# A change to a kernel

A Trainium2 kernel in raw Bass. Each change is traced through the code before it is run; then its result is given, and at the end why.

## The inputs

The reference program's inputs, by name, type and shape:

~~~text
x: float32 [128, 512]
src: int32 [2176]
dst: int32 [2176]
L0_gnn_W: float32 [8, 512, 64]
L0_gnn_a: float32 [8, 128, 1]
L0_ffn_r_w1: float32 [512, 128]
L0_ffn_r_b1: float32 [128]
L0_ffn_r_w2: float32 [128, 3]
L0_ffn_r_b2: float32 [3]
L0_ffn_wq0: float32 [512, 512]
L0_ffn_wk0: float32 [512, 512]
L0_ffn_wv0: float32 [512, 512]
L0_ffn_wo0: float32 [512, 512]
L0_ffn_wq1: float32 [512, 512]
L0_ffn_wk1: float32 [512, 256]
L0_ffn_wv1: float32 [512, 256]
L0_ffn_wo1: float32 [512, 512]
L0_ffn_wq2: float32 [512, 512]
L0_ffn_wk2: float32 [512, 64]
L0_ffn_wv2: float32 [512, 64]
L0_ffn_wo2: float32 [512, 512]
L1_gnn_norm1_g: float32 [512]
L1_gnn_norm1_b: float32 [512]
L1_gnn_norm2_g: float32 [512]
L1_gnn_norm2_b: float32 [512]
L1_gnn_W_conv: float32 [512, 512]
L1_gnn_b_conv: float32 [512]
L1_gnn_Wq: float32 [512, 512]
L1_gnn_Wk: float32 [512, 512]
L1_gnn_Wv: float32 [512, 512]
L1_gnn_Wo: float32 [512, 512]
L1_gnn_proj: float32 [256, 64]
L1_ffn_w_q: float32 [512, 512]
L1_ffn_keys: float32 [8, 256, 2, 32]
L1_ffn_weight_down_embed: float32 [2048, 512]
L1_ffn_weight_up_embed: float32 [2048, 512]
L2_gnn_virt_h: float32 [1, 512]
L2_gnn_virt_edge_index: int32 [2, 1]
L2_gnn_Wq: float32 [512, 512]
L2_gnn_Wk: float32 [512, 512]
L2_gnn_Wv: float32 [512, 512]
L2_gnn_bn_gamma: float32 [512]
L2_gnn_bn_beta: float32 [512]
L2_ffn_gate_Wk: float32 [512, 512]
L2_ffn_gate_bk: float32 [512]
L2_ffn_expert_queries: float32 [8, 512]
L2_ffn_Wqkv: float32 [8, 1536, 512]
L2_ffn_bqkv: float32 [8, 1536]
L2_ffn_Wo: float32 [8, 512, 512]
L2_ffn_bo: float32 [8, 512]
L2_ffn_g1: float32 [8, 512]
L2_ffn_be1: float32 [8, 512]
L2_ffn_W1: float32 [8, 64, 512]
L2_ffn_bf1: float32 [8, 64]
L2_ffn_W2: float32 [8, 512, 64]
L2_ffn_bf2: float32 [8, 512]
L2_ffn_g2: float32 [8, 512]
L2_ffn_be2: float32 [8, 512]
L3_gnn_W1: float32 [512, 512]
L3_gnn_b1: float32 [512]
L3_gnn_W2: float32 [512, 512]
L3_gnn_b2: float32 [512]
L3_gnn_W3: float32 [512, 512]
L3_gnn_b3: float32 [512]
L3_ffn_router_w: float32 [512, 8]
L3_ffn_router_b: float32 [8]
L3_ffn_Wi: float32 [8, 512, 2048]
L3_ffn_Wh: float32 [8, 512, 2048]
L3_ffn_b: float32 [8, 2048]
L3_ffn_Wo: float32 [8, 512, 512]
L3_ffn_bo: float32 [8, 512]
~~~

## The kernel

This version passes the check below. Parts that the changes do not touch are left out, as marked.

~~~python
from contextlib import ExitStack
import concourse.bass as bass
from concourse import mybir
F32 = mybir.dt.float32
BF16 = mybir.dt.bfloat16
I32 = mybir.dt.int32
U32 = mybir.dt.uint32
ALU = mybir.AluOpType
ACT = mybir.ActivationFunctionType
AX = mybir.AxisListType
P = 128
D = 512
CH = D // P
H = 8
DH = D // H
# ... lines 16 to 21 stand in the diff
KV_BANKS = (0, 1, 2, 6)
# ... lines 23 to 28 left out
E = 8
# ... lines 30 to 94 left out
LSTM_RANKS = (None, (0,), (3, 4), (2,), (5, 6), (1,))
# ... lines 96 to 123 left out
def build(nc, A, out):
    ctx = ExitStack()
    signals = {}
    def sig(name):
        name = STEP_BASE.get(name, (name, 0))[0]
        if name not in signals:
            signals[name] = ctx.enter_context(nc.semaphore(name))
        return signals[name]
    def at(name, value):
        return sig(name), STEP_BASE.get(name, (name, 0))[1] + value
    with ctx:
        def sb(name, shape, dt=F32):
            return ctx.enter_context(nc.sbuf_tensor(name, shape, dt))
        ps = ctx.enter_context(nc.psum_tensor("ps", [P, 8, 512], F32))
# ... lines 138 to 156 left out
        router_w = sb("router_w", [P, CH, E])
        router_b = sb("router_b", [P, E])
# ... lines 159 to 161 left out
        ident = sb("ident", [P, P])
        iota_i = sb("iota_i", [P, P], I32)
        iota_f = sb("iota_f", [P, P])
        minus_half = sb("minus_half", [P, CH])
        ones = sb("ones", [P, P])
# ... lines 167 to 183 left out
        y_t = sb("y_t", [P, CH, P])
# ... lines 185 to 193 left out
        t1 = sb("t1", [P, D])
# ... lines 195 to 200 left out
        ln_st = sb("ln_st", [P, 9])
        half_st = sb("half_st", [P, 15])
        part_st = sb("part_st", [P, 27])
        ln_mv = sb("ln_mv", [P, 2])
        ln_rstd = sb("ln_rstd", [P, 1])
# ... lines 206 to 233 left out
        gate8 = sb("gate8", [P, E])
        gated = sb("gated", [P, E])
# ... lines 236 to 238 left out
        gated_t = sb("gated_t", [E, P])
# ... lines 240 to 257 left out
        def matrix(name, n=D):
            return slot(name)[:, 0:CH * n].rearrange("p (c n) -> p c n", c=CH)
# ... lines 260 to 278 left out
        upper = big[:, 10 * P:11 * P]
        base8, keys8, top8, sp8, picked8, halfgate, oh0, oh1, mask8, slot2 = (
# ... lines 281 to 309 left out
        def _(sp):
# ... lines 311 to 375 left out
            sp.dma_start(router_b[:], A["router_b"].broadcast_to([P, E])).then_inc(sig("late_params_landed"), 16)
            load_l2_rows(0, 0)
            load_dense(DENSE[SLOTS])
            sp.wait_ge(*at("residual_summed", 2))
# ... lines 380 to 470 left out
            sp.wait_ge(*at("x_updated", 6))
# ... lines 472 to 524 left out
            sp.wait_ge(*at("x_updated", SUBLAYERS))
# ... lines 526 to 528 left out
        def _(pool):
            pool.memset(ident[:], 0.0).then_inc(sig("pool_cleared"), 1)
            pool.memset(gat_r[:], 0.0).then_inc(sig("pool_cleared"), 1)
            pool.memset(minus_half[:], -0.5).then_inc(sig("const_ready"), 1)
            pool.memset(ones[:], 1.0).then_inc(sig("const_ready"), 1)
# ... lines 534 to 545 left out
            def layer_norm_rstd(k):
                pool.wait_ge(*at("ln_var_ready", k + 1))
                pool.tensor_tensor(ln_rstd[:], ln_mv[:, 1:2], minus_half[:, 0:1], ALU.pow).then_inc(sig("ln_rstd_ready"), 1)
# ... lines 549 to 583 left out
            for k in range(2):
                pool.tensor_scalar(row_slots[:, k * P:(k + 1) * P], iota_f[:], float(k * P), None, ALU.add) \
                    .then_inc(sig("lstm_tables_ready"), 1)
            pool.affine_select(out=upper, in_=ones[:], compare_op=ALU.is_gt, fill=0.0, base=0,
# ... lines 588 to 596 left out
                    .then_inc(sig("l2_residual_ready"), 1)
# ... lines 598 to 604 stand in the diff
            residual_rows(1, 16)
# ... lines 606 to 621 left out
            pool.wait_ge(*at("x_updated", 6))
            for first, end in BIAS_SPANS:
                pool.memset(bias_spans[:, first:end], float(first)).then_inc(sig("lstm_tables_ready"), 1)
            layer_norm_rstd(7)
        @block.scalar
        def _(act):
            for tile, name in ((src_i[:], "src"), (dst_i[:], "dst")):
# ... lines 629 to 639 stand in the diff
                    for g in range(4):
# ... lines 641 to 645 left out
            for half in range(2):
                act.wait_ge(*at("gat_ht_projected", half + 1))
                nc.scalar.copy(qk_t[:, 2 * half:2 * half + 2, :].rearrange("p c n -> p (c n)"), ps[:, half, 0:2 * P]) \
# ... lines 649 to 655 left out
            nc.scalar.copy(prob_t[:, 4:8, :].rearrange("p h n -> p (h n)"), bank(6)).then_inc(sig("gat_prob_t_ready1"), 1)
# ... lines 657 to 666 left out
            for m in range(CH):
                nc.scalar.copy(gqa_wk[:, m].rearrange("p c n -> p (c n)"),
# ... lines 669 to 671 left out
            nc.scalar.copy(qk_t[:, 0:CH, :].rearrange("p c n -> p (c n)"), bank(0)).then_inc(sig("gqa_q_ready"), 1)
            exps("gqa_max_ready", "gqa_exps_ready", 0, DH ** -0.5)
            act.wait_ge(*at("gqa_prob_transposed", 2))
# ... lines 675 to 680 stand in the diff
            act.wait_ge(*at("perf_blocks_cleared", 1))
            act.wait_ge(*at("perf_qk_transposed", 1))
            for w in (1, 0):
                nc.scalar.copy(*perf_block(w, 0)).then_inc(sig("perf_t_ready_act"), 1)
            act.wait_ge(*at("perf_v_projected", 1))
            act.wait_ge(*at("v_cleared", 1))
            for a in range(2):
                r = slice(DH * a, DH * a + DH)
                last = nc.scalar.copy(pair_v[r, :, a, 0:DH],
# ... lines 690 to 699 left out
            nc.scalar.copy(ctxv[:], bank(3)).then_inc(sig("conv_h_ready"), 1)
            act.wait_ge(*at("perf_kv_done", 1))
            for k in (1, 3):
                nc.scalar.copy(kv_sb[:, k, :], ps[:, KV_BANKS[k], 0:4 * (DH + 1)]).then_inc(sig("perf_kv_ready_act"), 1)
            act.wait_ge(*at("perf_q_transposed", 1))
            nc.scalar.copy(prob_t[:, 4:8, :].rearrange("p h n -> p (h n)"), bank(5)).then_inc(sig("perf_q_t_ready1"), 1)
# ... lines 706 to 708 left out
                                            bias=cols[:, BCONV, c:c + 1])
# ... lines 710 to 715 stand in the diff
                .then_inc(sig("peer_q_rest_ready"), 1)
# ... lines 717 to 721 left out
            def diagonal(k):
# ... lines 723 to 725 left out
                nc.scalar.mul(x1_t[:, 1, :], ident[:], pickinv[:, 2 * k + 1:2 * k + 2]).then_inc(sig("peer_diag_ready1"), 1)
            for h in range(H):
                act.wait_ge(*at("peer_pick_step", PICK_STEPS * h + 1))
                nc.scalar.mul(negbest[:, h % 4:h % 4 + 1], best[:, h % 4, 0:1], -1.0).then_inc(sig("peer_negbest_ready"), 1)
# ... lines 730 to 734 left out
                if h == 3:
                    act.wait_ge(*at("gate_folded", 1))
                    nc.scalar.copy(ctxv[0:E, :], ps[0:E, 0, :]).then_inc(sig("gate_fold_ready"), 1)
                if h == 5:
# ... lines 739 to 744 stand in the diff
            for a in range(2):
                act.wait_ge(*at("exph_clipped", a + 1))
                nc.scalar.activation(prob[:, 4 * a:4 * a + 4, :], prob[:, 4 * a:4 * a + 4, :], ACT.Exp,
# ... lines 748 to 753 stand in the diff
                                 accum_out=small[:, 1:2]).then_inc(sig("gate_exp_ready"), 1)
# ... lines 755 to 760 left out
            def pair_q_copies(t):
                g = L2_PAIRS[t]
                act.wait_ge(*at(f"l2_gathered{g}", 1))
                nc.scalar.copy(z_t[:].rearrange("p c n -> p (c n)"), bank(0)).then_inc(sig(f"l2_gathered_t{g}"), 1)
                act.wait_ge(*at("l2_q_projected", t + 1))
                nc.scalar.copy(ctxv[:], bank(0)).then_inc(sig(f"l2_q_rows_ready{g}"), 1)
            def prob_t_copy(t):
                act.wait_ge(*at("l2_prob_transposed", t * 2 + 2))
                nc.scalar.copy(prob_t[:, 4:8, :].rearrange("p h n -> p (h n)"), bank(6)).then_inc(sig("l2_prob_t_ready1"), 1)
            def step_attended(t, b):
                act.wait_ge(*at("l2_attended", t + 1))
                nc.scalar.copy(ctx_t[:].rearrange("p c n -> p (c n)"), bank(b)).then_inc(sig("l2_ctx_t_ready"), 1)
# ... lines 773 to 775 left out
            def step_hidden(t, experts):
                act.wait_ge(*at("l2_x1_transposed", t + 1))
                nc.scalar.copy(x1_t[:].rearrange("p c n -> p (c n)"), bank(7)).then_inc(sig("l2_x1_t_ready"), 1)
# ... lines 779 to 838 left out
            for k in range(3):
                act.wait_ge(*at("gcn_h_projected", 2 * k + 1))
                nc.scalar.copy(ctxv[:, 0:D // 2], ps[:, 0, 0:D // 2]).then_inc(sig("gcn_h_ready0"), 1)
                if k < 2:
                    act.wait_ge(*at("gcn_mixed", 2 * k + 1))
                    for c in range(2):
# ... lines 845 to 850 stand in the diff
            gate_tiles = (prob[:, 0:4, :], prob[:, 4:8, :], prob_t[:, 0:4, :])
            def dense_gate(n, j, e):
                bias, scale, first = ((lstm_hb, 0.5, 0), (lstm_b, 1.0, 8), (lstm_hb, 0.5, 12))[j]
# ... lines 854 to 856 left out
                for c in range(CH):
                    last = nc.scalar.activation(gate_tiles[j][:, c, :], ps[:, j, c * P:(c + 1) * P], ACT.Tanh,
                                                bias=bias[:, bass.ds(e * 16 + (first + c), 1)], scale=scale)
# ... lines 860 to 870 left out
            def gathered_copy(n):
                act.wait_ge(*at("l3_gathered", routed_before(n) + 1))
                nc.scalar.copy(gathered_t[n].rearrange("p c n -> p (c n)"), bank(5)).then_inc(sig("l3_gathered_t_ready"), 1)
            def routed_h_copy(n):
                act.wait_ge(*at("l3_h_transposed", routed_before(n) + 1))
                nc.scalar.copy(h_t[n % 2][:].rearrange("p c n -> p (c n)"), bank(6)).then_inc(sig("l3_h_t_ready"), 1)
# ... lines 877 to 882 left out
            first = expert_of_rank(LSTM_RANKS[1][0])
# ... lines 884 to 907 left out
        def _(pe):
            def weights(name):
                pe.wait_ge(*at(f"dense_landed{DENSE.index(name) % SLOTS}", landed[name]))
            def keep_clock(b, times=8):
                for _ in range(times):
# ... lines 913 to 932 stand in the diff
            def scores(done):
                for g in range(4):
                    for a in range(2):
                        r = slice(DH * a, DH * a + DH)
# ... lines 937 to 940 left out
            def transpose_half(ready, done, n, a, b):
                pe.wait_ge(*at(ready, n * 2 + (a + 1)))
                for g in range(4):
                    last = pe.transpose(ps[:, b, g * P:(g + 1) * P], prob[:, 4 * a + g, :], ident[:])
# ... lines 945 to 954 left out
            def residual_first(banks, updated):
                pe.wait_ge(*at("x_updated", updated))
                for half, b in enumerate(banks):
                    pe.matmul(ps[:, b, 0:D // 2], ident[:], x[:, half * D // 2:(half + 1) * D // 2], start=True, stop=False)
            def residual_project(banks, in_t, w, chunks):
                for half, b in enumerate(banks):
# ... lines 961 to 963 left out
                    last.then_inc(sig("residual_summed"), 1)
            def residual_quarters(banks, updated):
                pe.wait_ge(*at("x_updated", updated))
                for c, b in enumerate(banks):
                    pe.matmul(ps[:, b, 0:P], ident[:], x[:, c * P:(c + 1) * P], start=True, stop=False)
            def residual_transposed(banks, first):
                for c, b in enumerate(banks):
                    pe.wait_ge(*at("bn_out_ready", first + c + 1))
                    pe.matmul(ps[:, b, 0:P], z_t[:, c, :], ident[:], start=False, stop=True) \
                        .then_inc(sig("residual_summed"), 1)
            def transpose_rows(b, rows):
                for c in range(CH):
                    last = pe.transpose(ps[:, b, c * P:(c + 1) * P], rows[:, c * P:(c + 1) * P], ident[:])
                return last
# ... lines 978 to 990 stand in the diff
# ... lines 991 to 1026 left out
            for c in range(CH):
                if c == 0:
                    pe.wait_ge(*at("route_rows_ready", 1))
                    pe.wait_ge(*at("ln_rstd_ready", 2))
                last = pe.matmul(ps[:, 2, c:c + 1], t1[:, c * P:(c + 1) * P], ln_rstd[:], start=True, stop=True)
# ... lines 1032 to 1040 left out
            pe.matmul(ps[0:1, 2, 16:19], r_hcol[:], r_w2[:], start=True, stop=True).then_inc(sig("route_logits_summed"), 1)
# ... lines 1042 to 1048 stand in the diff
                    for c in range(CH):
                        last = pe.matmul(ps[:, b, m * P:(m + 1) * P], w[:, m, c, :], y_t[:, c, :],
# ... lines 1051 to 1054 left out
            pe.transpose(ps[:, 6, 0:P], mean_ds[:], ident[:])
            pe.transpose(ps[:, 6, P:2 * P], gcn_ds[:], ident[:]).then_inc(sig("adjacency_transposed"), 1)
            project_copied(1, gqa_wk, "gqa_wk_copied").then_inc(sig("gqa_k_projected"), 1)
            pe.wait_ge(*at("gqa_wv_landed", 16))
            project_term(2, y_t, gqa_wv, 0)
# ... lines 1060 to 1062 left out
            for c in range(1, CH):
                last = project_term(2, y_t, gqa_wv, c)
# ... lines 1065 to 1073 left out
            pe.wait_ge(*at("gqa_wo_landed", 16))
# ... lines 1075 to 1085 stand in the diff
            last.then_inc(sig("perf_qk_projected"), 1)
            pe.wait_ge(*at("perf_rows_ready", 1))
            weights("perf_wv")
            project_term(1, x1_t, matrix("perf_wv"), 0)
            project_term(1, x1_t, matrix("perf_wv"), 1)
            pe.wait_ge(*at("perf_qk_ready", 1))
            transpose_rows(3, ctxv).then_inc(sig("perf_qk_transposed"), 1)
            project_term(1, x1_t, matrix("perf_wv"), 2)
            project_term(1, x1_t, matrix("perf_wv"), 3).then_inc(sig("perf_v_projected"), 1)
# ... lines 1095 to 1114 left out
            pe.transpose(ps[0:4, 2, P:2 * P], small[:, 4:8], ident[:]).then_inc(sig("perf_kmax_transposed"), 1)
# ... lines 1116 to 1120 left out
            project_term(3, z_t, matrix("conv"), 3).then_inc(sig("conv_h_projected"), 1)
# ... lines 1122 to 1155 left out
            for a in range(2):
                r = slice(DH * a, DH * a + DH)
                for g in range(4):
                    last = pe.matmul(ps[r, a, g * PERF_N:(g + 1) * PERF_N], ctxv[r, g * DH:(g + 1) * DH], ident[r, r],
# ... lines 1160 to 1165 left out
            for half in range(2):
                project_t(3 + 2 * half, x1_t, matrix("perf_wo"), chunks=2, first=2 * half) \
                    .then_inc(sig("perf_o_projected"), 1)
            residual_quarters((0, 1, 2, 4), 2)
            keep_clock(6, times=12)
# ... lines 1171 to 1180 stand in the diff
            for r in range(4):
                rows = slice(32 * r, 32 * r + 32)
# ... lines 1183 to 1223 left out
            for m in range(2):
                pe.wait_ge(*at("peer_weights_ready", m + 1))
                for half in range(2):
                    last = pe.matmul(ps[:, half, 0:D // 2], z_t[:, m, :], peer_up[:, m, half * D // 2:(half + 1) * D // 2],
                                     start=False, stop=(m == 1))
                    if m:
# ... lines 1230 to 1239 stand in the diff
            project_term(2, y_t, matrix("exph_wv"), 0)
            pe.wait_ge(*at("exph_q_ready", 1))
            pe.wait_ge(*at("exph_k_ready", 1))
            for a in range(2):
                r = slice(DH * a, DH * a + DH)
# ... lines 1245 to 1248 left out
            for c in range(1, CH):
                last = project_term(2, y_t, matrix("exph_wv"), c)
# ... lines 1251 to 1262 left out
            keep_clock(7, times=12)
# ... lines 1264 to 1270 stand in the diff
            def on_halves(b, in_t, w, columns=slice(0, D), started=False):
                for c in range(CH):
                    for r, w_of in zip(token_half, w):
                        last = pe.matmul(ps[r, b, 0:columns.stop - columns.start], in_t[:, c, r], w_of[:, c, columns],
                                         start=(c == 0 and not started), stop=(c == CH - 1))
                return last
            def expert_q(t, parts):
                p = L2_STEPS[t][0]
                l2_landed("q", p)
                for m in parts:
                    for c in range(CH):
                        last = pe.matmul(ps[:, 0, m * P:(m + 1) * P], l2_w("q", p)[:, c, m * P:(m + 1) * P],
                                         y_t[:, c, :], start=(c == 0), stop=(c == CH - 1))
# ... lines 1284 to 1408 left out
            def beside_pair(t):
                first, second = L2_STEPS[t + 2]
# ... lines 1411 to 1413 left out
                expert_k(first, range(CH))
# ... lines 1415 to 1422 left out
                step_v(t + 1)
# ... lines 1424 to 1429 stand in the diff
            expert_k(0, (0, 1))
            pe.wait_ge(*at("l2_mask_ready", 1))
            pe.wait_ge(*at("lstm_tables_ready", ROUTE_TABLES))
            pe.matmul(ps[:, 5, 8:16], ones[:], mask8, start=True, stop=True)
            pe.matmul(ps[:, 5, 16:24], upper, mask8, start=True, stop=True).then_inc(sig("l2_counted"), 1)
# ... lines 1435 to 1452 left out
            pe.transpose(ps[0:E, 1, 2 * P:3 * P], gated[:], ident[:]).then_inc(sig("l2_gates_turned"), 1)
# ... lines 1454 to 1461 left out
            pe.matmul(bank(2), gated_t[:], be2[:], start=True, stop=False)
# ... lines 1463 to 1469 left out
            keep_clock(1, times=2)
# ... lines 1471 to 1482 stand in the diff
                                         matrix(f"gcn_w{k + 1}")[:, c, half * D // 2:(half + 1) * D // 2],
# ... lines 1484 to 1488 left out
                for half in range(2):
# ... lines 1490 to 1497 left out
                                         start=False, stop=True)
# ... lines 1499 to 1505 stand in the diff
                    pe.wait_ge(*at("l3_gate_ready", 3 * (n - 1) + j + 1))
# ... lines 1507 to 1509 left out
            def routed_biases(n):
# ... lines 1511 to 1514 left out
                for j in range(3):
                    r = slice(32 * j, 32 * j + E)
# ... lines 1517 to 1551 left out
            def lstm_out(n, chunks=range(CH)):
# ... lines 1553 to 1560 left out
                if LSTM_STEPS[n] == DENSE_STEP:
                    for c in chunks:
# ... lines 1563 to 1565 left out
                if CH - 1 in chunks:
                    last.then_inc(sig("l3_o_projected"), 1)
            def lstm_scatter(n):
# ... lines 1569 to 1571 left out
                pe.wait_ge(*at("l3_expert_added", n + 1))
# ... lines 1573 to 1579 stand in the diff
                for m in chunks:
                    for c in range(CH):
                        last = pe.matmul(ps[:, 0, m * P:(m + 1) * P], l3_w(0, 0)[0][:, c, m * P:(m + 1) * P], y_t[:, c, :],
                                         start=(c == 0), stop=(c == CH - 1))
                return last
# ... lines 1585 to 1596 stand in the diff
            lstm_gates(1)
# ... lines 1598 to 1601 left out
            for k in range(2):
                last = pe.transpose(ps[:, 6, k * P:(k + 1) * P], scatter_rows[:, k * P:(k + 1) * P], ident[:])
# ... lines 1604 to 1618 left out
            lstm_out(5, (3,))
# ... lines 1620 to 1665 stand in the diff
                    dve.bn_stats(bn_st[:, c, 0:6], in_t[:, c, :])
            def batch_norm(k, in_t, gamma, beta):
                settle()
                for c in range(CH):
                    last = dve.bn_aggr(bn_mv[:, c, :], bn_st[:, c, :])
# ... lines 1671 to 1701 left out
            for stats in (ln_st[:, 6:8], half_st[:, 12:14], part_st[:, 24:26], bn_st[:, :, 6:8]):
                dve.memset(stats, 0.0)
            for stats in (ln_st[:, 8:9], half_st[:, 14:15], part_st[:, 26:27]):
                dve.memset(stats, D * EPS)
            dve.memset(bn_st[:, :, 8:9], P * EPS)
            settle()
# ... lines 1708 to 1713 stand in the diff
            dve.tensor_copy(dst_f[:], dst_i[:])
            dve.tensor_copy(iota_f[:], iota_i[:])
            settle()
            for hot, ends in ((src_hot, src_f), (dst_hot, dst_f)):
                dve.tensor_tensor(hot,
                                  iota_f[:].unsqueeze(1).broadcast_to([P, EDGES_PER_PARTITION, P]),
# ... lines 1720 to 1761 left out
            dve.scalar_tensor_tensor(x[:], t1[:], small[:, 2:3], x[:], ALU.mult, ALU.add).then_inc(sig("x_updated"), 1)
# ... lines 1763 to 1814 left out
            settle()
# ... lines 1816 to 1823 stand in the diff
            node_statistics(y_t)
            batch_norm(0, y_t, N1G, N1B)
# ... lines 1826 to 1867 left out
            halves = [slice(DH * a, DH * a + DH) for a in range(2)]
# ... lines 1869 to 1876 left out
            for a, r in enumerate(halves):
# ... lines 1878 to 1883 left out
            for half in range(2):
                dve.wait_ge(*at("perf_o_projected", half + 1))
                dve.tensor_tensor(ctx_t[:, 2 * half:2 * half + 2, :], ctx_t[:, 2 * half:2 * half + 2, :],
# ... lines 1887 to 1893 stand in the diff
            def searched(h, n):
# ... lines 1895 to 1941 left out
            def weight_sums(first, end):
                dve.wait_ge(*at("peer_pick_step", PICK_STEPS * end))
                dve.reciprocal(pickinv[:, first:end], picksum[:, first:end]).then_inc(sig("peer_inv_ready"), 1)
# ... lines 1945 to 1949 left out
            dve.tensor_scalar(x1_t[:, 1, :], ident[:], pickinv[:, H - 1:H], None, ALU.mult) \
                .then_inc(sig("peer_diag_ready1"), 1)
            dve.wait_ge(*at("peer_gelu_ready", 1))
            for m in range(2):
# ... lines 1954 to 1960 stand in the diff
            clip = 5.0 * DH ** 0.5
# ... lines 1962 to 1965 left out
            for a in range(2):
                s = slice(4 * a, 4 * a + 4)
# ... lines 1968 to 1981 left out
            dve.wait_ge(*at("exph_h_transposed", 1))
# ... lines 1983 to 1989 stand in the diff
                dve.max_index(gidx[:], gtop[:], gate8[:])
# ... lines 1991 to 2017 left out
            def aggregate(stats):
                settle()
                dve.bn_aggr(ln_mv[:], stats).then_inc(sig("l2_var_ready"), 1)
# ... lines 2021 to 2056 left out
            def add_expert(t, e):
# ... lines 2058 to 2060 left out
                dve.scalar_tensor_tensor(x[:] if t == LAST else acc[:], t1[:], rg[:], acc[:], ALU.mult, ALU.add) \
                    .then_inc(sig("x_updated" if t == LAST else "l2_expert_added"), 1)
            def keep_pair(t):
                second_norm(t)
                settle()
                dve.tensor_scalar(pair_rows[L2_PAIRS[t]], t1[:], ln_rstd[:], None, ALU.mult).then_inc(sig("l2_expert_added"), 1)
# ... lines 2067 to 2076 left out
            def slots_of_tokens(earlier):
                dve.tensor_tensor(sp8, sp8, earlier, ALU.add)
                settle()
                dve.tensor_tensor(oh0, oh0, sp8, ALU.mult)
                dve.tensor_tensor(oh1, oh1, sp8, ALU.mult)
                settle()
                dve.tensor_reduce(slot2[:, 0:1], oh0, AX.X, ALU.add)
                dve.tensor_reduce(slot2[:, 1:2], oh1, AX.X, ALU.add)
# ... lines 2085 to 2102 left out
            dve.tensor_tensor(mask8, oh0, oh1, ALU.add).then_inc(sig("l2_mask_ready"), 1)
# ... lines 2104 to 2111 left out
            dve.max_index(l2_order[:], top8, keys8).then_inc(sig("l2_order_ready"), 1)
# ... lines 2113 to 2174 left out
            dve.tensor_copy(gated_t[:], ps[0:E, 1, 2 * P:3 * P])
# ... lines 2176 to 2180 left out
            dve.wait_ge(*at("l2_mixed", 1))
# ... lines 2182 to 2187 stand in the diff
            for k in range(3):
                dve.wait_ge(*at("gcn_h_projected", 2 * k + 2))
                dve.tensor_copy(ctxv[:, D // 2:], ps[:, 2, 0:D // 2]).then_inc(sig("gcn_h_ready1"), 1)
                if k < 2:
                    dve.wait_ge(*at("gcn_mixed", 2 * k + 2))
                    for c in range(2):
# ... lines 2194 to 2204 stand in the diff
            dve.tensor_scalar(oh1, iota_f[:, 0:E], gidxf[:, 1:2], None, ALU.is_equal)
            settle()
# ... lines 2207 to 2213 stand in the diff
            dve.max_index(order[:], top8, keys8).then_inc(sig("router_order_ready"), 1)
# ... lines 2215 to 2221 stand in the diff
            dve.tensor_scalar(small[:, 8:16], iota_f[:, 0:E], gidxf[:, 1:2], gate8[:, 1:2], ALU.is_equal, ALU.mult)
            settle()
            dve.reciprocal(small[:, 4:5], small[:, 4:5])
            dve.tensor_tensor(gated[:], gated[:], small[:, 8:16], ALU.add)
            settle()
            dve.tensor_scalar(halfgate[:, 0:2], gate8[:, 0:2], small[:, 4:5], 0.5, ALU.mult, ALU.mult)
            dve.tensor_scalar(gated[:], gated[:], small[:, 4:5], None, ALU.mult).then_inc(sig("lstm_gated_ready"), 1)
            settle()
            dve.tensor_scalar(gate8[:], gated[:], 0.5, None, ALU.mult)
# ... lines 2231 to 2251 left out
                dve.tensor_copy(routed_out[n], bank(3 + n % 2)).then_inc(sig("l3_expert_added"), 1)
# ... lines 2253 to 2259 stand in the diff
            dve.tensor_scalar(scatter_rows, row_slots, slot2[:, 0:1], halfgate[:, 0:1], ALU.is_equal, ALU.mult)
# ... lines 2261 to 2266 left out
            for j in range(3):
                r = slice(32 * j, 32 * j + E)
                dve.tensor_tensor(base_by_expert[r], base_by_expert[r], ident[r, r], ALU.mult)
# ... lines 2270 to 2276 left out
            first = expert_of_rank(LSTM_RANKS[1][0])
# ... lines 2278 to 2281 left out
            lstm_add(0, gate8[:, 0:1]).then_inc(sig("l3_expert_added"), 1)
# ... lines 2283 to 2286 left out
            lstm_add(1, gate8[:, bass.ds(first, 1)]).then_inc(sig("l3_expert_added"), 1)
# ... lines 2288 to 2292 left out
            lstm_add(3, gate8[:, bass.ds(third, 1)]).then_inc(sig("l3_expert_added"), 1)
# ... lines 2294 to 2299 left out
            lstm_add(5, gate8[:, bass.ds(second, 1)]).then_inc(sig("x_updated"), 1)
# ... lines 2301 to 2379 left out
~~~

## The check

Each version is built for the chip and then run in the instruction-level simulator with its race detector on. The run must end, and the outputs must be finite and agree with the reference within bounds. A version can fail by a data race, a semaphore race, a deadlock, NaN or inf, wrong values, a read of memory that it has not written, or a refusal by the build. The simulator fills memory that was never written with NaN and refuses most reads of bytes that still belong to an earlier tile.

## Change 1, to the kernel above

~~~diff
--- before.py
+++ after.py
@@ -16,6 +16,8 @@
 EDGES_PER_PARTITION = 2176 // P
 EPS = 1e-5
 SUBLAYERS = 8
+NORMS_OF_ROWS = tuple(range(SUBLAYERS))
+SPLIT_NORMS = tuple(k for k in NORMS_OF_ROWS if k != 1)
 PERF_N = 64
 PERF_M = 256
 PERF_EPS = 1e-6
@@ -598,7 +600,8 @@
             def inner_norms(t, first):
                 pool.wait_ge(*at("l2_var_ready", t * 2 + first))
                 pool.tensor_tensor(ln_rstd[:], ln_mv[:, 1:2], minus_half[:, 0:1], ALU.pow).then_inc(sig("l2_rstd_ready"), 1)
-            pool.wait_ge(*at("y_ready", 12))
+            pool.wait_ge(*at("y_ready0", 6))
+            pool.wait_ge(*at("y_ready1", 6))
             residual_rows(0, 16)
             inner_norms(0, 1)
             pool.wait_ge(*at("l2_prob_ready", 4))
@@ -629,11 +632,23 @@
                 act.dma_start(tile, A[name]).then_inc(sig("edges_landed"), 16)
             act.preload_act_table(ACT.Exp)
             def layer_norm_t(k):
-                for half in range(2):
-                    act.wait_ge(*at("y_transposed", 2 * k + half + 1))
-                    last = nc.scalar.copy(y_t[:, 2 * half:2 * half + 2, :].rearrange("p c n -> p (c n)"),
-                                          ps[:, 7 - half, 0:2 * P])
-                last.then_inc(sig("y_t_ready"), 1)
+                n = NORMS_OF_ROWS.index(k) + 1
+                if k in SPLIT_NORMS:
+                    act.wait_ge(*at("y_centred", SPLIT_NORMS.index(k) + 1))
+                    act.wait_ge(*at("ln_rstd_ready", k + 1))
+                    nc.scalar.mul(y[:, D // 2:], y[:, D // 2:], ln_rstd[:]).then_inc(sig("y_ready1"), 1)
+                for half in range(1 if k in SPLIT_NORMS else 2):
+                    act.wait_ge(*at(f"y_transposed{half}", n))
+                    nc.scalar.copy(y_t[:, 2 * half:2 * half + 2, :].rearrange("p c n -> p (c n)"), ps[:, 7 - half, 0:2 * P]) \
+                        .then_inc(sig(f"y_t_ready{half}"), 1)
+            def residual_copies(summed, parts, halves):
+                for half, src in enumerate(halves):
+                    act.wait_ge(*at("residual_summed", summed + parts * (half + 1) // 2))
+                    out_half = x[:, half * D // 2:(half + 1) * D // 2]
+                    last = nc.scalar.copy(out_half if parts == 2 else out_half.rearrange("p (b n) -> p b n", b=2), src)
+                last.then_inc(sig("x_updated"), 1)
+            def residual_halves(banks):
+                return [ps[:, b, 0:D // 2] for b in banks]
             def exps(scores_max, done, n, scale, halves=range(2)):
                 for a in halves:
                     act.wait_ge(*at(scores_max, n * 2 + (a + 1)))
@@ -675,6 +690,7 @@
             nc.scalar.copy(prob_t[:, 4:8, :].rearrange("p h n -> p (h n)"), bank(7)).then_inc(sig("gqa_prob_t_ready1"), 1)
             act.wait_ge(*at("gqa_attended", 1))
             nc.scalar.copy(ctx_t[:].rearrange("p c n -> p (c n)"), bank(4)).then_inc(sig("gqa_ctx_t_ready"), 1)
+            residual_copies(0, 2, residual_halves((2, 3)))
             layer_norm_t(2)
             act.wait_ge(*at("perf_qk_projected", 1))
             nc.scalar.mul(ctxv[:], bank(0), DH ** -0.25).then_inc(sig("perf_qk_ready"), 1)
@@ -710,6 +726,7 @@
             last.then_inc(sig("conv_t_ready"), 1)
             act.wait_ge(*at("perf_ctx_transposed", 1))
             ctx_half(nc.scalar.copy, 1).then_inc(sig("perf_ctx_t_ready1"), 1)
+            residual_copies(2, 4, [ps[:, 0:2, 0:P], ps[:, 2:5:2, 0:P]])
             layer_norm_t(3)
             act.wait_ge(*at("peer_q_projected", 2))
             nc.scalar.mul(qk_t[:, 2:4, :].rearrange("p c n -> p (c n)"), ps[:, 5, 0:2 * P], (1.0 + EPS) ** -0.5) \
@@ -739,6 +756,7 @@
                     act.wait_ge(*at("gate_fold_transposed", 1))
                     nc.scalar.copy(gate_m[:].rearrange("p c e -> p (c e)"), ps[:, 0, 0:(CH + 1) * E]) \
                         .then_inc(sig("gate_m_ready"), 1)
+            residual_copies(6, 2, residual_halves((0, 1)))
             layer_norm_t(4)
             act.wait_ge(*at("exph_q_projected", 1))
             nc.scalar.copy(qk_t[:, 0:CH, :].rearrange("p c n -> p (c n)"), bank(0)).then_inc(sig("exph_q_ready"), 1)
@@ -748,6 +766,7 @@
                                      scale=DH ** -0.5).then_inc(sig("exph_exp_ready"), 1)
             act.wait_ge(*at("exph_v_projected", 1))
             nc.scalar.copy(heads_v[:, :, 0:DH], bank_heads(2)).then_inc(sig("exph_v_ready"), 1)
+            residual_copies(8, 4, [ps[:, 1 + c:3 + c, 0:P] for c in (0, 2)])
             layer_norm_t(5)
             act.wait_ge(*at("gate_max_ready", 1))
             nc.scalar.activation(gate8[:], gate8[:], ACT.Exp, bias=small[:, 0:1], scale=D ** -0.5,
@@ -845,6 +864,7 @@
                         last = nc.scalar.activation(z_t[:, c, :], ps[:, 1, c * P:(c + 1) * P], ACT.Relu,
                                                     bias=cols[:, GCNB1 + k, c:c + 1])
                     last.then_inc(sig("gcn_z_ready0"), 1)
+            residual_copies(12, 2, residual_halves((1, 3)))
             layer_norm_t(7)
             act.wait_ge(*at("router_max_ready", 1))
             nc.scalar.activation(gate8[:], gated[:], ACT.Exp, bias=small[:, 0:1]).then_inc(sig("router_exp_ready"), 1)
@@ -913,20 +933,25 @@
                     pe.matmul(ps[:, b, 3 * P:4 * P], ident[:], ident[:], start=True, stop=True)
             def layer_norm_transpose(k):
                 for half in range(2):
-                    pe.wait_ge(*at("y_ready", 2 * k + half + 1))
+                    pe.wait_ge(*at(f"y_ready{half}", NORMS_OF_ROWS.index(k) + 1))
                     for c in range(2):
                         f = (2 * half + c) * P
                         last = pe.transpose(ps[:, 7 - half, c * P:(c + 1) * P], y[:, f:f + P], ident[:])
-                    last.then_inc(sig("y_transposed"), 1)
+                    last.then_inc(sig(f"y_transposed{half}"), 1)
+            def normalised_chunk(k, c):
+                if c % 2 == 0:
+                    pe.wait_ge(*at(f"y_t_ready{c // 2}", NORMS_OF_ROWS.index(k) + 1))
             def project_term(b, in_t, w, c):
                 return pe.matmul(bank(b), in_t[:, c, :], w[:, c, :], start=(c == 0), stop=(c == CH - 1))
             def project(b, in_t, w):
                 for c in range(CH):
                     last = project_term(b, in_t, w, c)
                 return last
-            def project_t(b, in_t, w, chunks=CH, first=0, n=P):
+            def project_t(b, in_t, w, chunks=CH, first=0, n=P, norm=None):
                 for m in range(chunks):
                     for c in range(CH):
+                        if norm is not None and m == 0:
+                            normalised_chunk(norm, c)
                         last = pe.matmul(ps[:, b, m * n:(m + 1) * n], w[:, c, (first + m) * P:(first + m + 1) * P],
                                          in_t[:, c, 0:n], start=(c == 0), stop=(c == CH - 1))
                 return last
@@ -978,13 +1003,14 @@
             pe.wait_ge(*at("const_ready", 3))
             keep_clock(6, times=9)
             layer_norm_transpose(0)
-            pe.wait_ge(*at("y_t_ready", 1))
             gat_w = slot("l0_W").rearrange("p (m c n) -> p m c n", m=CH, c=CH)
             pe.wait_ge(*at("gat_w_first_landed", 16))
             for m in range(CH):
                 if m == 2:
                     weights("l0_W")
                 for c in range(CH):
+                    if m == 0:
+                        normalised_chunk(0, c)
                     last = pe.matmul(ps[:, m // 2, m % 2 * P:(m % 2 + 1) * P], gat_w[:, m, c, :], y_t[:, c, :],
                                      start=(c == 0), stop=(c == CH - 1))
                 if m % 2 == 1:
@@ -1042,7 +1068,8 @@
             pe.wait_ge(*at("counts_ready", 1))
             pe.transpose(ps[:, 5, 0:P], cnt_sd[:], ident[:]).then_inc(sig("counts_transposed"), 1)
             keep_clock(1, times=9)
-            pe.wait_ge(*at("y_t_ready", 2))
+            for c in (0, 2):
+                normalised_chunk(1, c)
             def project_copied(b, w, copied):
                 for m in range(CH):
                     pe.wait_ge(*at(copied, m + 1))
@@ -1075,11 +1102,11 @@
             residual_project((2, 3), ctx_t, gqa_wo, CH)
             keep_clock(7, times=7)
             layer_norm_transpose(2)
-            pe.wait_ge(*at("y_t_ready", 3))
             pe.wait_ge(*at("x_updated", 2))
             weights("perf_wq")
             weights("perf_wk")
             for c in range(CH):
+                normalised_chunk(2, c)
                 for w, name in enumerate(("perf_wq", "perf_wk")):
                     last = pe.matmul(ps[DH * w:DH * w + DH, 0, :], y_t[:, c, 0:PERF_N], matrix(name)[:, c, :],
                                      start=(c == 0), stop=(c == CH - 1))
@@ -1171,10 +1198,9 @@
             residual_transposed((0, 1, 2, 4), 1 * CH)
             keep_clock(6, times=7)
             layer_norm_transpose(3)
-            pe.wait_ge(*at("y_t_ready", 4))
             pe.wait_ge(*at("x_updated", 3))
             weights("peer_wq")
-            project_t(0, y_t, matrix("peer_wq"), chunks=2).then_inc(sig("peer_q_projected"), 1)
+            project_t(0, y_t, matrix("peer_wq"), chunks=2, norm=3).then_inc(sig("peer_q_projected"), 1)
             project_t(5, y_t, matrix("peer_wq"), chunks=2, first=2).then_inc(sig("peer_q_projected"), 1)
             pe.wait_ge(*at("peer_q_ready", 1))
             pe.wait_ge(*at("late_params_landed", 160))
@@ -1230,10 +1256,9 @@
                         last.then_inc(sig("residual_summed"), 1)
             keep_clock(7, times=7)
             layer_norm_transpose(4)
-            pe.wait_ge(*at("y_t_ready", 5))
             pe.wait_ge(*at("x_updated", 4))
             weights("exph_wq")
-            project_t(0, y_t, matrix("exph_wq")).then_inc(sig("exph_q_projected"), 1)
+            project_t(0, y_t, matrix("exph_wq"), norm=4).then_inc(sig("exph_q_projected"), 1)
             weights("exph_wk")
             project_t(1, y_t, matrix("exph_wk")).then_inc(sig("exph_k_projected"), 1)
             weights("exph_wv")
@@ -1264,7 +1289,6 @@
             residual_transposed(range(1, 5), 2 * CH)
             keep_clock(7, times=7)
             layer_norm_transpose(5)
-            pe.wait_ge(*at("y_t_ready", 6))
             pe.wait_ge(*at("x_updated", 5))
             def l2_landed(kind, p):
                 pe.wait_ge(*at(f"weights_landed{L2_SLOT[kind, p]}", L2_LANDED[kind, p]))
@@ -1424,6 +1448,7 @@
                 step_scores(t + 2)
             pe.wait_ge(*at("gate_m_ready", 1))
             for c in range(CH):
+                normalised_chunk(5, c)
                 last = pe.matmul(ps[:, 5, 0:E], y_t[:, c, :], gate_m[:, c, :], start=(c == 0), stop=(c == CH - 1))
             last.then_inc(sig("gate_scored"), 1)
             expert_q(0, range(CH))
@@ -1471,12 +1496,13 @@
             step_h2(5)
             keep_clock(1, times=26)
             layer_norm_transpose(6)
-            pe.wait_ge(*at("y_t_ready", 7))
             pe.wait_ge(*at("gcn_sd_ready", 1))
             for k in range(3):
                 weights(f"gcn_w{k + 1}")
                 for half in range(2):
                     for c in range(CH):
+                        if k == 0 and half == 0:
+                            normalised_chunk(6, c)
                         if k and half == 0 and c % 2 == 0:
                             pe.wait_ge(*at(f"gcn_z_ready{c // 2}", k))
                         last = pe.matmul(ps[:, 2 * half, 0:D // 2], (z_t if k else y_t)[:, c, :],
@@ -1499,7 +1525,6 @@
                     last.then_inc(sig("gcn_mixed" if k < 2 else "residual_summed"), 1)
             keep_clock(7, times=7)
             layer_norm_transpose(7)
-            pe.wait_ge(*at("y_t_ready", 8))
             pe.wait_ge(*at("x_updated", 7))
             def bank_taken(n, j):
                 if n:
@@ -1573,7 +1598,8 @@
                 pe.matmul(bank(7), scatter[:, SLOT_STEP[n] * P:(SLOT_STEP[n] + 1) * P], routed_out[n],
                           start=(n == 2), stop=(n == 4)).then_inc(sig("l3_scattered"), 1)
             for c in range(CH):
-                last = pe.matmul(ps[:, 6, 0:E], y_t[:, c, :], router_w[:, c, :], start=(c == 0), stop=(c == CH - 1))
+                normalised_chunk(7, c)
+                last = pe.matmul(ps[:, 5, 0:E], y_t[:, c, :], router_w[:, c, :], start=(c == 0), stop=(c == CH - 1))
             last.then_inc(sig("router_scored"), 1)
             weights_landed(0, 0)
             def first_gate(chunks):
@@ -1585,12 +1611,12 @@
             first_gate((0, 1))
             pe.wait_ge(*at("router_mask_ready", 1))
             pe.wait_ge(*at("lstm_tables_ready", LSTM_TABLES))
-            pe.matmul(ps[:, 6, 8:16], ones[:], mask8, start=True, stop=True)
-            pe.matmul(ps[:, 6, 16:24], upper, mask8, start=True, stop=True).then_inc(sig("router_counted"), 1)
+            pe.matmul(ps[:, 5, 8:16], ones[:], mask8, start=True, stop=True)
+            pe.matmul(ps[:, 5, 16:24], upper, mask8, start=True, stop=True).then_inc(sig("router_counted"), 1)
             first_gate((2, 3)).then_inc(sig("l3_gates_projected"), 1)
             lstm_gates(0, (1,))
             pe.wait_ge(*at("lstm_gated_ready", 1))
-            pe.transpose(ps[0:E, 5, 0:P], gated[:], ident[:]).then_inc(sig("lstm_gated_transposed"), 1)
+            pe.transpose(ps[0:E, 6, 0:P], gated[:], ident[:]).then_inc(sig("lstm_gated_transposed"), 1)
             lstm_gates(0, (2,))
             pe.wait_ge(*at("lstm_gated_t_ready", 1))
             pe.matmul(bank(7), gated_t[:], lstm_bo[:], start=True, stop=True).then_inc(sig("lstm_bo_shared"), 1)
@@ -1620,46 +1646,44 @@
         @block.vector
         def _(dve):
             settle = dve.drain
+            def split_norm(k):
+                right, left = slice(D // 2, D), slice(0, D // 2)
+                settle()
+                dve.tensor_scalar(y[:, right], x[:, right], ln_mv[:, 0:1], None, ALU.subtract).then_inc(sig("y_centred"), 1)
+                dve.wait_ge(*at("ln_rstd_ready", k + 1))
+                dve.tensor_scalar(y[:, left], x[:, left], ln_mv[:, 0:1], ln_rstd[:], ALU.subtract, ALU.mult) \
+                    .then_inc(sig("y_ready0"), 1)
+            def second_half_t(k):
+                dve.wait_ge(*at("y_transposed1", NORMS_OF_ROWS.index(k) + 1))
+                dve.tensor_copy(y_t[:, 2:4, :].rearrange("p c n -> p (c n)"), ps[:, 6, 0:2 * P]).then_inc(sig("y_t_ready1"), 1)
             def layer_norm(k):
                 settle()
                 dve.bn_stats(ln_st[:, 0:6], x[:])
                 settle()
                 dve.bn_aggr(ln_mv[:], ln_st[:]).then_inc(sig("ln_var_ready"), 1)
+                split_norm(k)
+            def layer_norm_routed(k):
+                settle()
+                dve.bn_stats(ln_st[:, 0:6], x[:])
+                settle()
+                dve.bn_aggr(ln_mv[:], ln_st[:]).then_inc(sig("ln_var_ready"), 1)
+                settle()
+                dve.tensor_scalar(t1[:], x[:], ln_mv[:, 0:1], None, ALU.subtract).then_inc(sig("route_rows_ready"), 1)
                 settle()
                 dve.wait_ge(*at("ln_rstd_ready", k + 1))
-                for half in (slice(0, D // 2), slice(D // 2, D)):
-                    dve.tensor_scalar(y[:, half], x[:, half], ln_mv[:, 0:1], ln_rstd[:], ALU.subtract, ALU.mult) \
-                        .then_inc(sig("y_ready"), 1)
-            def layer_norm_routed(k):
-                settle()
-                dve.bn_stats(ln_st[:, 0:6], x[:])
-                settle()
-                dve.bn_aggr(ln_mv[:], ln_st[:]).then_inc(sig("ln_var_ready"), 1)
-                settle()
-                dve.tensor_scalar(t1[:], x[:], ln_mv[:, 0:1], None, ALU.subtract).then_inc(sig("route_rows_ready"), 1)
-                settle()
-                dve.wait_ge(*at("ln_rstd_ready", k + 1))
-                for half in (slice(0, D // 2), slice(D // 2, D)):
-                    dve.tensor_scalar(y[:, half], t1[:, half], ln_rstd[:], None, ALU.mult).then_inc(sig("y_ready"), 1)
+                for n, half in enumerate((slice(0, D // 2), slice(D // 2, D))):
+                    dve.tensor_scalar(y[:, half], t1[:, half], ln_rstd[:], None, ALU.mult).then_inc(sig(f"y_ready{n}"), 1)
             def residual_halves(banks):
                 return [ps[:, b, 0:D // 2] for b in banks]
-            def residual_norm(k, summed, parts, halves):
+            def residual_norm(k, summed, parts, updated):
                 stats = half_st if len(parts) == 2 else part_st
                 for n, part in enumerate(parts):
                     dve.wait_ge(*at("residual_summed", summed + n + 1))
                     dve.bn_stats(stats[:, 6 * n:6 * n + 6], part)
                 settle()
                 dve.bn_aggr(ln_mv[:], stats[:]).then_inc(sig("ln_var_ready"), 1)
-                settle()
-                dve.wait_ge(*at("ln_rstd_ready", k + 1))
-                shaped = lambda tile, half, src: tile[:, half * D // 2:(half + 1) * D // 2] if len(src.shape) == 2 else \
-                    tile[:, half * D // 2:(half + 1) * D // 2].rearrange("p (b n) -> p b n", b=2)
-                for half, src in enumerate(halves):
-                    dve.tensor_scalar(shaped(y, half, src), src, ln_mv[:, 0:1], ln_rstd[:], ALU.subtract, ALU.mult) \
-                        .then_inc(sig("y_ready"), 1)
-                for half, src in enumerate(halves):
-                    last = dve.tensor_copy(shaped(x, half, src), src)
-                last.then_inc(sig("x_updated"), 1)
+                dve.wait_ge(*at("x_updated", updated))
+                split_norm(k)
             def node_statistics(in_t, chunks=range(CH)):
                 settle()
                 for c in chunks:
@@ -1708,6 +1732,7 @@
             dve.memset(gat_l[32:40], 1.0)
             dve.wait_ge(*at("x_landed", 16))
             layer_norm(0)
+            second_half_t(0)
             dve.wait_ge(*at("edges_landed", 32))
             dve.wait_ge(*at("iota_ready", 1))
             dve.tensor_copy(src_f[:], src_i[:])
@@ -1816,8 +1841,10 @@
             for a in range(2):
                 last = dve.memset(pair_v[DH * a:DH * a + DH, :, a, DH:DH + 1], 1.0)
             last.then_inc(sig("v_cleared"), 1)
-            residual_norm(2, 0, residual_halves((2, 3)), residual_halves((2, 3)))
-            dve.wait_ge(*at("y_t_ready", 3))
+            residual_norm(2, 0, residual_halves((2, 3)), 2)
+            second_half_t(2)
+            dve.wait_ge(*at("y_t_ready0", 3))
+            settle()
             dve.tensor_copy(x1_t[:].rearrange("p c (a n) -> p c a n", a=2),
                             y_t[:, :, 0:PERF_N].unsqueeze(2).broadcast_to([P, CH, 2, PERF_N])).then_inc(sig("perf_rows_ready"), 1)
             dve.wait_ge(*at("params_landed", 48))
@@ -1887,7 +1914,8 @@
                                   ps[:, 3 + 2 * half, 0:2 * P].rearrange("p (c n) -> p c n", c=2), ALU.add)
                 node_statistics(ctx_t, (2 * half, 2 * half + 1))
             batch_norm(1, ctx_t, N2G, N2B)
-            residual_norm(3, 2, [ps[:, b, 0:P] for b in (0, 1, 2, 4)], [ps[:, 0:2, 0:P], ps[:, 2:5:2, 0:P]])
+            residual_norm(3, 2, [ps[:, b, 0:P] for b in (0, 1, 2, 4)], 3)
+            second_half_t(3)
             dve.wait_ge(*at("peer_q_projected", 1))
             dve.tensor_scalar(qk_t[:, 0:2, :].rearrange("p c n -> p (c n)"), ps[:, 0, 0:2 * P], (1.0 + EPS) ** -0.5, None,
                               ALU.mult).then_inc(sig("peer_q_ready"), 1)
@@ -1954,7 +1982,8 @@
                 dve.wait_ge(*at("peer_head_added", H + m))
                 dve.tensor_tensor(z_t[:, m, :], ps[:, 6 + m, 0:P], x1_t[:, 2 + m, :], ALU.mult) \
                     .then_inc(sig("peer_weights_ready"), 1)
-            residual_norm(4, 6, residual_halves((0, 1)), residual_halves((0, 1)))
+            residual_norm(4, 6, residual_halves((0, 1)), 4)
+            second_half_t(4)
             dve.memset(heads_v[:, :, DH:DH + 1], 1.0)
             dve.wait_ge(*at("exph_k_projected", 1))
             dve.tensor_copy(qk_t[:, CH:, :].rearrange("p c n -> p (c n)"), bank(1)).then_inc(sig("exph_k_ready"), 1)
@@ -1983,7 +2012,8 @@
             dve.tensor_tensor(ctx_t[:], y_t[:], bank_chunks(0), ALU.add)
             node_statistics(ctx_t)
             batch_norm(2, ctx_t, BNG, BNB)
-            residual_norm(5, 8, [ps[:, 1 + c, 0:P] for c in range(CH)], [ps[:, 1 + c:3 + c, 0:P] for c in (0, 2)])
+            residual_norm(5, 8, [ps[:, 1 + c, 0:P] for c in range(CH)], 5)
+            second_half_t(5)
             def top2():
                 dve.max(gtop[:], gate8[:])
                 settle()
@@ -2182,6 +2212,7 @@
             dve.tensor_tensor(acc[:], acc[:], bank(2), ALU.add)
             add_expert(5, e7)
             layer_norm(6)
+            second_half_t(6)
             settle()
             dve.tensor_tensor(x[:], x[:], gcn_b3[:], ALU.add).then_inc(sig("gcn_x_ready"), 1)
             settle()
@@ -2194,11 +2225,12 @@
                         last = dve.tensor_scalar(z_t[:, 2 + c, :], ps[:, 3, c * P:(c + 1) * P],
                                                  cols[:, GCNB1 + k, 2 + c:3 + c], 0.0, ALU.add, ALU.max)
                     last.then_inc(sig("gcn_z_ready1"), 1)
-            residual_norm(7, 12, residual_halves((1, 3)), residual_halves((1, 3)))
+            residual_norm(7, 12, residual_halves((1, 3)), 7)
+            second_half_t(7)
             dve.tensor_scalar(lstm_hb[:], lstm_b[:], 0.5, None, ALU.mult).then_inc(sig("lstm_hb_ready"), 1)
             dve.memset(keys8[:, 0:1], -1000.0)
             dve.wait_ge(*at("router_scored", 1))
-            dve.tensor_tensor(gate8[:], ps[:, 6, 0:E], router_b[:], ALU.add)
+            dve.tensor_tensor(gate8[:], ps[:, 5, 0:E], router_b[:], ALU.add)
             settle()
             top2()
             dve.tensor_scalar(oh0, iota_f[:, 0:E], gidxf[:, 0:1], None, ALU.is_equal)
@@ -2207,7 +2239,7 @@
             dve.tensor_tensor(mask8, oh0, oh1, ALU.add).then_inc(sig("router_mask_ready"), 1)
             dve.tensor_scalar(small[:, 0:1], gtop[:, 0:1], -1.0, None, ALU.mult)
             dve.wait_ge(*at("router_counted", 1))
-            dve.scalar_tensor_tensor(keys8[:, 1:E], ps[:, 6, 9:16], 8.0, iota_f[:, 1:E], ALU.mult, ALU.subtract)
+            dve.scalar_tensor_tensor(keys8[:, 1:E], ps[:, 5, 9:16], 8.0, iota_f[:, 1:E], ALU.mult, ALU.subtract)
             settle()
             dve.max(top8, keys8)
             settle()
@@ -2215,7 +2247,7 @@
             dve.tensor_copy(gated[:], gtop[:]).then_inc(sig("router_max_ready"), 1)
             dve.wait_ge(*at("lstm_tables_ready", LSTM_TABLES))
             bases_of_experts()
-            slots_of_tokens(ps[:, 6, 16:24])
+            slots_of_tokens(ps[:, 5, 16:24])
             dve.wait_ge(*at("router_exp_ready", 1))
             dve.tensor_tensor(small[:, 4:5], gate8[:, 0:1], gate8[:, 1:2], ALU.add)
             dve.tensor_scalar(gated[:], iota_f[:, 0:E], gidxf[:, 0:1], gate8[:, 0:1], ALU.is_equal, ALU.mult)
@@ -2253,7 +2285,7 @@
             def expert_of_rank(r):
                 return dve.value_load(order[0:1, r:r + 1], min_val=0, max_val=E - 1)
             dve.wait_ge(*at("lstm_gated_transposed", 1))
-            dve.tensor_copy(gated_t[:], ps[0:E, 5, 0:P]).then_inc(sig("lstm_gated_t_ready"), 1)
+            dve.tensor_copy(gated_t[:], ps[0:E, 6, 0:P]).then_inc(sig("lstm_gated_t_ready"), 1)
             settle()
             dve.memset(small[:, 3:4], 0.0).then_inc(sig("gather_ready"), 1)
             lstm_cell(0)
~~~

### Trace

1. The hunks, in order.
- Constants: `NORMS_OF_ROWS` = 0..7, `SPLIT_NORMS` = (0,2,3,4,5,6,7).
- Pool: wait `y_ready` 12 becomes `y_ready0` 6 and `y_ready1` 6.
- ScalarE `layer_norm_t`: for split norms it scales `y[:, D // 2:]` in place and copies only bank 7 to `y_t[:, 0:2]`. New `residual_copies` copies PSUM halves into `x` and increments `x_updated`.
- ScalarE calls `residual_copies` before norms 2, 3, 4, 5, 7, on banks (2,3), (0,1,2,4), (0,1), (1..4), (1,3).
- PE: per-half semaphores `y_ready{half}`, `y_transposed{half}`, `y_t_ready{half}`; `normalised_chunk` replaces each `y_t_ready` wait.
- PE router: scores and counts move from bank 6 to bank 5; the `gated` transpose moves from bank 5 to bank 6.
- VectorE: `split_norm`, `second_half_t` (bank 6 to `y_t[:, 2:4]`); `residual_norm` loses its PSUM normalisation and `x` copies, and waits `x_updated`.
- VectorE: router reads follow the bank swap.

2. New names. `at` uses `STEP_BASE.get(name, (name, 0))`, so each new name gets its own semaphore at base 0. Seven names come, three go. The table and the total count are left out.

3. Counts of the split semaphores.
- `y_ready0`: VectorE once per norm, k=0 by `split_norm`, k=1 by `layer_norm_routed` with n=0. Value after norm k is k+1.
- `y_ready1`: ScalarE at k=0 (1), VectorE at k=1 (2), ScalarE at k=2..7 (3..8). Could the k=1 increment overtake the k=0 one? VectorE reaches norm 1 only after `second_half_t(0)`, which waits `y_transposed1` 1, which follows PE's wait on `y_ready1` 1. Ordered.
- `y_t_ready1`: VectorE at k=0, ScalarE at k=1, VectorE from k=2. ScalarE's k=1 copy needs `y_transposed1` 2, behind VectorE's norm 1, itself behind `second_half_t(0)`. Sound.
- `y_centred`: index+1 gives 1 at k=0, 2 at k=2, 7 at k=7, matching seven `split_norm` calls.
- Pool's 12 = 2·6 becomes 6 and 6, that is norm 5 complete. Equal.

4. `x_updated`. Value 1 comes from VectorE's `scalar_tensor_tensor`, values 2 to 5 from ScalarE before norms 2 to 5, 6 from `add_expert` at `LAST`, 7 from ScalarE before norm 7, 8 from the last `lstm_add`. `residual_norm` waits 2, 3, 4, 5, 7. Same totals as before. No cycle: ScalarE waits only `residual_summed`, which PE raises before `layer_norm_transpose(k)`; then `y_centred` follows `x_updated`, and `y_ready1` follows `y_centred`. For norm 4, PE's last matmuls wait `peer_weights_ready`, raised by VectorE before `residual_norm(4, ...)`. The chain runs forward.

5. `residual_copies` wait values and shapes. `summed + parts * (half + 1) // 2` with parts=2 gives summed+1 and summed+2; with parts=4, summed+2 and summed+4. Norm 3: waits 4 and 6, sources `ps[:, 0:2, 0:P]` and `ps[:, 2:5:2, 0:P]` (banks 2, 4), shape [128,2,128] against `x` half rearranged with b=2. Shapes agree and the data is complete when read. A ScalarE fp32 read of PSUM into SBUF is legal.

6. Who else touches those banks at that moment? Norm 2:
- PE increments `residual_summed` to 1 on the last matmul into bank 2.
- VectorE: `dve.wait_ge(*at("residual_summed", summed + n + 1))` with n=0 waits for 1, then `dve.bn_stats(stats[:, 0:6], part)` reads `ps[:, 2, 0:256]`.
- ScalarE: `act.wait_ge(*at("residual_summed", summed + parts * (half + 1) // 2))` waits for 1, then `nc.scalar.copy` reads `ps[:, 2, 0:256]`.
Both are released by the same increment and read the same bank on all 128 partitions. Does anything order them? ScalarE's copy waits on no VectorE signal; `ln_var_ready` is waited on by Pool, not ScalarE. VectorE's `wait_ge(*at("x_updated", updated))` stands after `bn_aggr`, so it orders `split_norm` behind the copies but not `bn_stats`. ScalarE's previous instruction is the `ctx_t` copy that PE needs before `residual_project`, so ScalarE is idle at that wait. The old code did both reads on VectorE. The Trainium skill, page "PSUM — Partial Sum Buffer", states that any two engines on one bank and quadrant at once raise a collision error, a ScalarE read against a VectorE read included, and that colliding readers mostly get wrong data. This is an unordered bank conflict.

7. The same pair at the other norms. Bank 3 at value 2 (norm 2). Norm 3: ScalarE at value 4 reads banks 0 and 1 while VectorE at value 4 reads bank 1; at value 6 ScalarE reads banks 2, 4 and VectorE bank 4. Norm 4: banks 0, 1 at 7, 8. Norm 5: bank 2 at 10, bank 4 at 12. Norm 7: banks 1, 3 at 13, 14. Every `residual_copies` call repeats the conflict.

8. Writes into `x` moved to ScalarE. At norm 2 the earlier readers are `residual_first` on PE, which finishes before `residual_summed` since matmuls complete in program order (the Trainium skill, "TensorE: Matmul & The Clock Gate"), and VectorE's norm 1 reads, which precede `y_ready0` 2 and so PE's later work. Whether Pool's `residual_rows` reads of `y` are covered lies in lines left out.

9. `y` right half. VectorE centres it and raises `y_centred`; ScalarE waits that and `ln_rstd_ready` k+1 before the in-place multiply, which overlaps its input exactly. VectorE's left write is disjoint. `split_norm` drains before reading `ln_mv`. The earlier PE read of `y` by the norm transposes finished before `y_transposed1`, which VectorE waited on. Arithmetic (x−mean)·rstd is unchanged.

10. Banks 7 and 6 after the transposes. ScalarE reads bank 7 after `y_transposed0` while PE writes bank 6; VectorE reads bank 6 after `y_transposed1`. Different banks. PE's projections at c=0,1 now start before bank 6 is read, into banks 0, 0, 0, 0, 5, 0 and, for the router, bank 5 instead of 6; that swap keeps PE off bank 6. The later `gated` transpose into bank 6 follows `normalised_chunk(7, 2)`. The router's count matmuls wait `router_mask_ready`, behind VectorE's read of `ps[:, 5, 0:E]`. Other users of banks 5 and 6 in the LSTM section are partly left out.

11. Early PE writes into bank 0 at norms 3 and 4, a residual bank. PE waits `x_updated` 3 or 4 (ScalarE copies done) and `y_ready0`, which follows VectorE's `bn_stats`. Both readers have finished.

12. VectorE reads of `y_t`. At norm 2, `y_t_ready0` 3 and `settle()` precede the `x1_t` copy. At norm 4, `ctx_t = y_t + bank 0` follows `exph_k_projected`, behind both `y_t_ready` waits on PE. After `second_half_t(6)` a `settle()` precedes the update of `x`; ScalarE's norm 6 multiply reads only `y`.

13. Weighing. Counts balance, no cycle appears, shapes and operands are legal. The fault that the printed lines show is step 6: ScalarE's copy and VectorE's `bn_stats` read one PSUM bank on the same `residual_summed` value with no ordering, first at norm 2 on bank 2, on every schedule. The forecast is a data race in the form of a PSUM bank conflict, met before any wrong value could be judged.

Verdict before the run: it fails with a data race (chance of passing: 17 in 100).

### Result

The version failed with a data race.

~~~text
PsumBankConflict: PSUM bank conflict (core 0): Activation READ(ps) and the earlier DVE READ(ps) both use PSUM bank 2, partitions 0-31, and nothing orders them: the earlier instruction is DVE instruction #84 and engine Activation is only synchronized with DVE instructions through #80.
Prior Instruction I-3805 : DVE BNStats wait:S[residual_summed]>=1 out=[dt.float32@half_st_set:[[15, 128], [1, 6]]] in=[dt.float32@ps_set+1024:[[4096, 128], [1, 256]]] 
Current Instruction I-887 : ACT TensorCopy wait:S[residual_summed]>=1 out=[dt.float32@x_set:[[512, 128], [1, 256]]] in=[dt.float32@ps_set+1024:[[4096, 128], [1, 256]]] 
~~~

## Trying a fix

Step 6 already names this fault. The Activation `TensorCopy` I-887 is `residual_copies` at norm 2, and the DVE `BNStats` I-3805, DVE instruction #84, is the `bn_stats` there; both wait for `residual_summed` 1 and read bank 2. Activation knows DVE only through #80. Step 7's other norms need the same missing order.

~~~diff
--- before.py
+++ after.py
@@ -642,5 +642,6 @@
                     nc.scalar.copy(y_t[:, 2 * half:2 * half + 2, :].rearrange("p c n -> p (c n)"), ps[:, 7 - half, 0:2 * P]) \
                         .then_inc(sig(f"y_t_ready{half}"), 1)
-            def residual_copies(summed, parts, halves):
+            def residual_copies(k, summed, parts, halves):
+                act.wait_ge(*at("ln_var_ready", k + 1))
                 for half, src in enumerate(halves):
                     act.wait_ge(*at("residual_summed", summed + parts * (half + 1) // 2))
@@ -691,5 +692,5 @@
             act.wait_ge(*at("gqa_attended", 1))
             nc.scalar.copy(ctx_t[:].rearrange("p c n -> p (c n)"), bank(4)).then_inc(sig("gqa_ctx_t_ready"), 1)
-            residual_copies(0, 2, residual_halves((2, 3)))
+            residual_copies(2, 0, 2, residual_halves((2, 3)))
             layer_norm_t(2)
             act.wait_ge(*at("perf_qk_projected", 1))
@@ -727,5 +728,5 @@
             act.wait_ge(*at("perf_ctx_transposed", 1))
             ctx_half(nc.scalar.copy, 1).then_inc(sig("perf_ctx_t_ready1"), 1)
-            residual_copies(2, 4, [ps[:, 0:2, 0:P], ps[:, 2:5:2, 0:P]])
+            residual_copies(3, 2, 4, [ps[:, 0:2, 0:P], ps[:, 2:5:2, 0:P]])
             layer_norm_t(3)
             act.wait_ge(*at("peer_q_projected", 2))
@@ -757,5 +758,5 @@
                     nc.scalar.copy(gate_m[:].rearrange("p c e -> p (c e)"), ps[:, 0, 0:(CH + 1) * E]) \
                         .then_inc(sig("gate_m_ready"), 1)
-            residual_copies(6, 2, residual_halves((0, 1)))
+            residual_copies(4, 6, 2, residual_halves((0, 1)))
             layer_norm_t(4)
             act.wait_ge(*at("exph_q_projected", 1))
@@ -767,5 +768,5 @@
             act.wait_ge(*at("exph_v_projected", 1))
             nc.scalar.copy(heads_v[:, :, 0:DH], bank_heads(2)).then_inc(sig("exph_v_ready"), 1)
-            residual_copies(8, 4, [ps[:, 1 + c:3 + c, 0:P] for c in (0, 2)])
+            residual_copies(5, 8, 4, [ps[:, 1 + c:3 + c, 0:P] for c in (0, 2)])
             layer_norm_t(5)
             act.wait_ge(*at("gate_max_ready", 1))
@@ -865,5 +866,5 @@
                                                     bias=cols[:, GCNB1 + k, c:c + 1])
                     last.then_inc(sig("gcn_z_ready0"), 1)
-            residual_copies(12, 2, residual_halves((1, 3)))
+            residual_copies(7, 12, 2, residual_halves((1, 3)))
             layer_norm_t(7)
             act.wait_ge(*at("router_max_ready", 1))
~~~

`ln_var_ready` reaches k + 1 only after every `bn_stats` of norm k and the drain, so each copy now starts after VectorE has left the banks. VectorE waits `x_updated` only after raising that count, so no cycle forms. No semaphore is added. The remaining risk is a second fault behind the first, in users of `y`, `y_t`, `x` or banks 5 and 6 in lines left out; the printed waits cover theirs, so passing is likely. Chance of passing: 84 in 100.

The patched version passed the check.

The run confirms that with the `ln_var_ready` wait no conflict remains in the simulator; the patched version was not run on a chip. The patch cures the fault but adds more order than needed: even the first copy waits for all statistics of its norm and `bn_aggr`, giving up its overlap with the later `bn_stats`. The `residual_summed` waits there become redundant. All five calls are mended; none was tested alone.

## Why change 1 failed

The rule is that two engines must not access one PSUM bank and 32-partition quadrant at once, a read against a read included. It comes from the message and from the Trainium skill, page "PSUM — Partial Sum Buffer". Before the change both reads stood on VectorE, so no pair of engines existed.

A chip would be harmed too whenever the two reads overlap in time: that page reports a collision error with status 1004 and mostly wrong data for colliding readers (not run here).

The trace in hindsight. Step 6 decided it. One sentence of step 9 is false at norm 2: there is no `second_half_t(1)`, so the wait on `y_transposed1` 2 is ScalarE's, not VectorE's. VectorE's write of `y` at norm 2 follows PE's norm 1 read of `y` through `residual_summed` instead. In step 12, ScalarE's multiply reads `ln_rstd` as well as `y`; it does not read `x`. Neither slip touches the forecast. The repeats in step 7 recount correctly but were not run in the failing version, since the check stopped at the first. Steps 2, 8 and 10 rested partly on left-out lines. The patched version keeps the per-half semaphores, ScalarE's writes into `x` and the swap of banks 5 and 6, and it passed, so those doubts close for that version, in the simulator only.

To carry over. When a PSUM read moves to another engine, list every other engine that touches that bank and quadrant between the producer's signal and the next write, readers included. Two readers released by the same semaphore value are unordered unless one waits, directly or through a chain of other waits, on the other's completion.
